# A change to a kernel

A Trainium2 kernel in Tile for eight cores. Each change is traced through the code before it is run; then its result is given, and at the end why.

## The inputs

From the reference program:

~~~python
kernel_name = 'mk_prb_d1_jaxref_r4_4f3c0f'
~~~

The reference program's inputs, by name, type and shape, before any split over the cores:

~~~text
L0_attn_x: bfloat16 [8, 1024, 256]
L0_attn_Wq: bfloat16 [256, 256]
L0_attn_Wk: bfloat16 [256, 256]
L0_attn_Wv: bfloat16 [256, 256]
L0_attn_Eq: bfloat16 [129, 16]
L0_attn_Ek: bfloat16 [129, 16]
L0_attn_Ev: bfloat16 [129, 16]
L0_ffn_w_router: bfloat16 [256, 8]
L0_ffn_wi: bfloat16 [8, 256, 1024]
L0_ffn_wo: bfloat16 [8, 1024, 256]
~~~

## The kernel

This version passes the check below.

~~~python
import concourse.bass as bass
from concourse import mybir
BF = mybir.dt.bfloat16
F32 = mybir.dt.float32
I32 = mybir.dt.int32
ALU = mybir.AluOpType
ACTF = mybir.ActivationFunctionType
AX = mybir.AxisListType
RW = 32 * 192 + 64
def input_shard_spec():
    return {"L0_attn_x": (("core_a", "core_b", "hbm"), None, None)}
def kernel(tc, ins, outs):
    from contextlib import ExitStack
    nc = tc.nc
    V, S, G, PE = nc.vector, nc.scalar, nc.gpsimd, nc.tensor
    x_d = ins["L0_attn_x"]
    out = outs[0]
    def mm(o, lhsT, rhs, start=True, stop=True):
        return PE.matmul(o, lhsT=lhsT, rhs=rhs, start=start, stop=stop, skip_group_check=True)
    scr0 = nc.dram_tensor("scr0", [256, 16], BF, kind="Internal")
    scr1 = nc.dram_tensor("scr1", [256, 16], BF, kind="Internal")
    skw = {(g, s): nc.dram_tensor(f"skw{g}{s}", [128, RW], BF, kind="Internal") for g in range(4) for s in "qk"}
    es = ExitStack()
    with es:
        base = es.enter_context(tc.sbuf_pool(name="base", bufs=1))
        lgp = es.enter_context(tc.psum_pool(name="lgp", bufs=2))
        pop = es.enter_context(tc.psum_pool(name="pop", bufs=1))
        msp = es.enter_context(tc.psum_pool(name="msp", bufs=3))
        def bank(name="mb"):
            return msp.tile([128, 512], F32, name=name, tag="mb")
        mo = ExitStack()
        mpool = mo.enter_context(tc.sbuf_pool(name="mpool", bufs=1, side="right"))
        eo_ = ExitStack()
        early = eo_.enter_context(tc.sbuf_pool(name="early", bufs=1, side="right"))
        xt = base.tile([128, 8, 256], BF, name="xt")
        xv = x_d[0].rearrange("(t p) d -> p t d", p=128)
        for c in range(4):
            nc.sync.dma_start(out=xt[:, 2 * c:2 * c + 2, :], in_=xv[:, 2 * c:2 * c + 2, :])
        Er, Eb = {}, {}
        for nm in ("q", "k", "v"):
            d = ins["L0_attn_E" + nm]
            Er[nm] = early.tile([128, 16], BF, name="Er" + nm)
            nc.scalar.dma_start(out=Er[nm][:], in_=d[0:128, :])
            Eb[nm] = early.tile([128, 2, 16], BF, name="Eb" + nm)
            nc.scalar.dma_start(out=Eb[nm][:, 0, :], in_=d[0:1, :].partition_broadcast(128))
            nc.scalar.dma_start(out=Eb[nm][:, 1, :], in_=d[128:129, :].partition_broadcast(128))
        Er1q = early.tile([128, 16], BF, name="Er1q")
        nc.scalar.dma_start(out=Er1q[:], in_=ins["L0_attn_Eq"][1:129, :])
        Wraw = {}
        for nm in ("q", "k", "v"):
            Wraw[nm] = early.tile([128, 2, 256], BF, name="W" + nm)
            nc.sync.dma_start(out=Wraw[nm][:], in_=ins["L0_attn_W" + nm][:, :].rearrange("(k p) e -> p k e", p=128))
        wr = early.tile([128, 2, 8], BF, name="wr")
        nc.sync.dma_start(out=wr[:], in_=ins["L0_ffn_w_router"][:, :].rearrange("(k p) e -> p k e", p=128))
        ident = base.tile([128, 128], BF, name="ident")
        identL = base.tile([128, 128], BF, name="identL")
        identR = base.tile([128, 128], BF, name="identR")
        ones = base.tile([128, 128], BF, name="ones")
        triu = base.tile([128, 128], BF, name="triu")
        anti = base.tile([128, 128], BF, name="anti")
        iota_c = base.tile([128, 128], BF, name="iota_c")
        mneg = {s: base.tile([128, 128], BF, name="mneg" + s) for s in "qk"}
        V.memset(ones[:], 1.0)
        G.affine_select(out=ident[:], in_=ones[:], pattern=[[-1, 128]], compare_op=ALU.is_equal, fill=0.0,
                        base=0, channel_multiplier=1)
        G.affine_select(out=anti[:], in_=ones[:], pattern=[[1, 128]], compare_op=ALU.is_equal, fill=0.0,
                        base=-127, channel_multiplier=1)
        G.memset(mneg["q"][:], -1.0)
        G.memset(mneg["k"][:], -1.0)
        G.affine_select(out=mneg["q"][:], in_=mneg["q"][:], pattern=[[1, 128]], compare_op=ALU.is_ge, fill=0.0,
                        base=-127, channel_multiplier=1)
        G.affine_select(out=mneg["k"][0:64], in_=mneg["k"][0:64], pattern=[[1, 128]], compare_op=ALU.is_ge, fill=0.0,
                        base=-63, channel_multiplier=1)
        G.affine_select(out=mneg["k"][64:128], in_=mneg["k"][64:128], pattern=[[1, 128]], compare_op=ALU.is_ge,
                        fill=0.0, base=-127, channel_multiplier=1)
        G.affine_select(out=triu[:], in_=ones[:], pattern=[[1, 128]], compare_op=ALU.is_ge, fill=0.0,
                        base=0, channel_multiplier=-1)
        G.iota(iota_c[:], pattern=[[1, 128]], base=0, channel_multiplier=0, allow_small_or_imprecise_dtypes=True)
        V.memset(identL[:], 0.0)
        V.memset(identR[:], 0.0)
        V.tensor_copy(identL[0:64, 0:64], ident[0:64, 0:64])
        V.tensor_copy(identR[64:128, 64:128], ident[64:128, 64:128])
        pidx = base.tile([128, 1], I32, name="pidx")
        pmod = base.tile([128, 1], I32, name="pmod")
        rowc = base.tile([128, 2], F32, name="rowc")
        G.iota(pidx[:], pattern=[[0, 1]], base=0, channel_multiplier=1)
        V.tensor_single_scalar(pmod[:], pidx[:], 31, op=ALU.bitwise_and)
        V.tensor_scalar(rowc[:, 0:1], pmod[:], 17.0, None, op0=ALU.is_equal)
        V.tensor_scalar(rowc[:, 1:2], pmod[:], 16.0, None, op0=ALU.is_equal)
        A = {nm: base.tile([128, 4, 1024], BF, name="A" + nm) for nm in ("q0", "q1", "k0", "k1")}
        Vt = [base.tile([128, 8, 288], BF, name=f"V{i}") for i in range(2)]
        EVT = base.tile([128, 256, 16], BF, name="EVT")
        EVC = base.tile([128, 64, 2, 16], BF, name="EVC")
        OT = base.tile([128, 4, 1024], BF, name="OT")
        OTp = base.tile([128, 4, 1024], BF, name="OTp")
        TK = base.tile([128, 128], BF, name="TK")
        TQ = base.tile([128, 128], BF, name="TQ")
        NB = 3
        bqs = [base.tile([128, 4, 832], BF, name=f"bq{i}") for i in range(NB)]
        bks = [base.tile([128, 4, 832], BF, name=f"bk{i}") for i in range(NB)]
        for b in bks + bqs:
            G.memset(b[:], 0.0)
        pp_ = es.enter_context(tc.sbuf_pool(name="pp_", bufs=3))
        st_ = ExitStack()
        stp = st_.enter_context(tc.sbuf_pool(name="stp", bufs=1))
        stgs = [stp.tile([128, 64 + 16 * 192], BF, name=f"stg{i}") for i in range(3)]
        for i, s_ in enumerate(stgs):
            G.memset(s_[:], 0.0)
        st = early.tile([128, 8, 6], F32, name="st")
        mv = early.tile([128, 8, 2], F32, name="mv")
        rstd = early.tile([128, 8], F32, name="rstd")
        nmr = early.tile([128, 8], F32, name="nmr")
        epst = early.tile([128, 1], F32, name="epst")
        V.memset(epst[:], 1e-5)
        for t in range(8):
            V.bn_stats(st[:, t, :], xt[:, t, :])
            V.bn_aggr(mv[:, t, :], st[:, t, :])
        S.activation(rstd[:], mv[:, :, 1], ACTF.Ln, bias=epst[:])
        S.activation(rstd[:], rstd[:], ACTF.Exp, scale=-0.5)
        V.scalar_tensor_tensor(nmr[:], mv[:, :, 0], -1.0, rstd[:], op0=ALU.mult, op1=ALU.mult)
        xh = mpool.tile([128, 8, 256], BF, name="xh")
        xhT = early.tile([128, 2, 1024], BF, name="xhT")
        xlT = early.tile([128, 2, 1024], BF, name="xlT")
        Wp = {}
        for nm in ("q", "k"):
            Wp[nm] = early.tile([128, 2, 16, 32], BF, name="Wp" + nm)
            G.memset(Wp[nm][:], 0.0)
            for k in range(2):
                G.tensor_copy(Wp[nm][:, k, :, 0:16], Wraw[nm][:, k, :].rearrange("p (h d) -> p h d", d=16))
        Dd = {}
        for nm in ("q", "k", "v"):
            Dd[nm] = early.tile([128, 2, 16], BF, name="D" + nm)
            for i in range(2):
                V.tensor_tensor(Dd[nm][:, i, :], Er[nm][:], Eb[nm][:, i, :], op=ALU.subtract)
        Dq1 = early.tile([128, 16], BF, name="Dq1")
        V.tensor_tensor(Dq1[:], Er1q[:], Eb["q"][:, 0, :], op=ALU.subtract)
        ppt = early.tile([128, 2, 16], F32, name="ppt")
        pdf = early.tile([128, 2, 16], F32, name="pdf")
        ppr = early.tile([128, 2], F32, name="ppr")
        V.tensor_tensor(ppt[:, 0, :], Dd["q"][:, 0, :], Dd["k"][:, 0, :], op=ALU.mult)
        for a, nm in enumerate("qk"):
            V.tensor_tensor(pdf[:, a, :], Eb[nm][:, 1, :], Eb[nm][:, 0, :], op=ALU.subtract)
        V.tensor_tensor(ppt[:, 1, :], pdf[:, 0, :], pdf[:, 1, :], op=ALU.mult)
        V.reduce_sum(ppr[:], ppt[:], axis=AX.X)
        V.tensor_tensor(ppr[:, 0:1], ppr[:, 0:1], ppr[:, 1:2], op=ALU.subtract)
        Ds = early.tile([128, 2, 4, 32], BF, name="Ds")
        V.memset(Ds[:], 0.0)
        V.tensor_copy(Ds[:, 0, :, 0:16], Dd["k"][:, 1:2, :].to_broadcast([128, 4, 16]))
        V.tensor_copy(Ds[:, 1, :, 0:16], Dq1[:].unsqueeze(1).to_broadcast([128, 4, 16]))
        V.tensor_copy(Ds[:, 0, :, 17:18], ppr[:, 0:1].unsqueeze(1).to_broadcast([128, 4, 1]))
        for n, (tab, mov) in enumerate(((TK, anti), (TQ, ident))):
            tp = bank("tp")
            mm(tp[:, 0:128], Ds[:, n, :, :], mov[:])
            V.tensor_copy(tab[:], tp[:, 0:128])
        bvec = base.tile([128, 4], F32, name="bvec")
        bp = bank("bp")
        for a, nm in enumerate(("q", "k")):
            ebs = early.tile([128, 2, 4, 32], BF, name="Ebs" + nm)
            V.memset(ebs[:], 0.0)
            for i in range(2):
                V.tensor_copy(ebs[:, i, :, 0:16], Eb[nm][:, i:i + 1, :].to_broadcast([128, 4, 16]))
                mm(bp[:, 2 * a + i:2 * a + i + 1], ebs[0:1, i, :, :], ones[0:1, 0:1])
        for i in range(2):
            V.tensor_tensor(bvec[:, i:i + 1], bp[:, i:i + 1], rowc[:, 0:1], op=ALU.add)
            V.tensor_tensor(bvec[:, 2 + i:3 + i], bp[:, 2 + i:3 + i], rowc[:, 1:2], op=ALU.subtract)
        for t in range(8):
            V.tensor_scalar(xh[:, t, :], xt[:, t, :], mv[:, t, 0:1], rstd[:, t:t + 1], op0=ALU.subtract, op1=ALU.mult)
        ev = 0
        for hf in range(2):
            for k in range(2):
                tp = bank("tp")
                for tt in range(4):
                    t = hf * 4 + tt
                    mm(tp[:, tt * 128:(tt + 1) * 128], xh[:, t, k * 128:(k + 1) * 128], ident[:])
                (S.copy if k else V.tensor_copy)(xhT[:, k, hf * 512:(hf + 1) * 512], tp[:])
        def proj(g):
            for a, nm in enumerate(("k", "q")):
                b0 = 2 if nm == "k" else 0
                for hf in range(2):
                    pj = bank("pj")
                    for k in range(2):
                        mm(pj[:], Wp[nm][:, k, 4 * g:4 * g + 4, :], xhT[:, k, hf * 512:(hf + 1) * 512], k == 0, k == 1)
                    for i in range(2):
                        dst = A[nm + str(i)][:, g, hf * 512:(hf + 1) * 512]
                        bv = bvec[:, b0 + i:b0 + i + 1]
                        if i == 0:
                            S.activation(dst, pj[:], ACTF.Identity, bias=bv)
                        else:
                            V.tensor_scalar(dst, pj[:], bv, None, op0=ALU.add)
        for g in range(4):
            proj(g)
        for i in range(2):
            G.memset(Vt[i][:], 1.0)
        for t in range(8):
            pj = bank("pj")
            for k in range(2):
                mm(pj[:, 0:256], xhT[:, k, t * 128:(t + 1) * 128], Wraw["v"][:, k, :], k == 0, k == 1)
            for i in range(2):
                V.tensor_tensor(Vt[i][:, t, 0:272].rearrange("p (h d) -> p h d", d=17)[:, :, 0:16],
                                pj[:, 0:256].rearrange("p (h d) -> p h d", d=16),
                                Eb["v"][:, i:i + 1, :].to_broadcast([128, 16, 16]), op=ALU.add)
        def ev_tables():
            zt = early.tile([128, 16], BF, name="zt")
            V.memset(zt[:], 0.0)
            nc.sync.dma_start(out=scr0[0:128, :], in_=zt[:])
            nc.sync.dma_start(out=scr0[128:256, :], in_=Dd["v"][:, 0, :])
            nc.sync.dma_start(out=scr1[0:128, :], in_=Dd["v"][:, 1, :])
            nc.sync.dma_start(out=scr1[128:256, :], in_=zt[:])
            G.memset(EVC[:], 0.0)
            for i, sc in enumerate((scr0[:, :], scr1[:, :])):
                er = early.tile([128, 128, 16], BF, name="er")
                nc.sync.dma_start(out=er[:], in_=bass.AP(tensor=sc.tensor, offset=sc.offset + 16,
                                                         ap=[[16, 128], [16, 128], [1, 16]]))
                for c4 in range(4):
                    tp = bank("tp")
                    mm(tp[:], anti[:], er[:, c4 * 32:c4 * 32 + 32, :])
                    S.copy(EVT[:, i * 128 + c4 * 32:i * 128 + c4 * 32 + 32, :],
                           tp[:].rearrange("p (c d) -> p c d", d=16))
            G.tensor_copy(EVC[64:128, :, 0, :], EVT[64:128, 192:256, :])
            G.tensor_copy(EVC[0:64, :, 1, :], EVT[0:64, 0:64, :])
        slot = mpool.tile([128, 8, 8], F32, name="slot")
        prb = mpool.tile([128, 8, 8], BF, name="prb")
        def router():
            for t2 in range(4):
                tp = bank("tp")
                for tt in range(2):
                    t = t2 * 2 + tt
                    xf = early.tile([128, 256], F32, name="xf", bufs=2)
                    xl = early.tile([128, 256], BF, name="xl", bufs=2)
                    G.tensor_scalar(xf[:], xt[:, t, :], mv[:, t, 0:1], rstd[:, t:t + 1],
                                    op0=ALU.subtract, op1=ALU.mult)
                    G.tensor_tensor(xl[:], xf[:], xh[:, t, :], op=ALU.subtract)
                    for k in range(2):
                        mm(tp[:, k * 256 + tt * 128:k * 256 + (tt + 1) * 128], xl[:, k * 128:(k + 1) * 128], ident[:])
                V.tensor_copy(xlT[:, :, t2 * 256:(t2 + 1) * 256], tp[:].rearrange("p (k l) -> p k l", k=2))
            lgs = early.tile([128, 8, 8], F32, name="lgs")
            m8 = early.tile([128, 8, 8], F32, name="m8")
            rp = bank("rp")
            for t in range(8):
                for n, (src, k) in enumerate(((xhT, 0), (xhT, 1), (xlT, 0), (xlT, 1))):
                    mm(rp[:, t * 8:t * 8 + 8], src[:, k, t * 128:(t + 1) * 128], wr[:, k, :], n == 0, n == 3)
            V.tensor_copy(lgs[:], rp[:, 0:64].rearrange("p (t e) -> p t e", e=8))
            for t in range(8):
                V.max(m8[:, t, :], lgs[:, t, :])
            mk = early.tile([128, 2, 8, 8], BF, name="mk")
            for kk in range(2):
                V.tensor_tensor(mk[:, kk], lgs[:], m8[:, :, kk:kk + 1].to_broadcast([128, 8, 8]), op=ALU.is_equal)
            pr = early.tile([128, 8, 8], F32, name="pr")
            ssum = early.tile([128, 8], F32, name="ssum")
            V.tensor_tensor(pr[:], lgs[:], m8[:, :, 0:1].to_broadcast([128, 8, 8]), op=ALU.subtract)
            S.activation(pr[:], pr[:], ACTF.Exp)
            V.reduce_sum(ssum[:], pr[:], axis=AX.X)
            V.reciprocal(ssum[:], ssum[:])
            V.tensor_tensor(prb[:], pr[:], ssum[:].unsqueeze(2).to_broadcast([128, 8, 8]), op=ALU.mult)
            cp = bank("cp")
            mkf = mk[:].rearrange("p k t e -> p (k t) e")
            mm(cp[:, 0:128], triu[:], mk[:].rearrange("p k t e -> p (k t e)"), True, False)
            for s in range(15):
                mm(cp[:, (s + 1) * 8:128], ones[:], mkf[:, s:s + 1, :].to_broadcast([128, 15 - s, 8]), False, s == 14)
            cm = early.tile([128, 2, 64], F32, name="cm")
            V.tensor_tensor(cm[:], cp[:, 0:128].rearrange("p (k f) -> p k f", k=2),
                            mk[:].rearrange("p k t e -> p k (t e)"), op=ALU.mult)
            V.scalar_tensor_tensor(slot[:].rearrange("p t e -> p (t e)"), cm[:, 0, :], -1.0, cm[:, 1, :],
                                   op0=ALU.add, op1=ALU.add)
        wts = {}
        def load_wi(e):
            w = wpool.tile([128, 2, 1024], BF, name="wi")
            nc.sync.dma_start(out=w[:], in_=ins["L0_ffn_wi"][e].rearrange("(k p) f -> p k f", p=128))
            wts["i", e] = w
        def load_wo(e):
            w = wpool.tile([128, 8, 256], BF, name="wo")
            nc.sync.dma_start(out=w[:], in_=ins["L0_ffn_wo"][e].rearrange("(k p) f -> p k f", p=128))
            wts["o", e] = w
        def moe():
            DT = mpool2.tile([128, 8, 1024], BF, name="DT")
            eo = mpool2.tile([128, 8, 256], BF, name="eo")
            hst = mpool2.tile([128, 4, 8, 128], BF, name="hst")
            sprs = mpool2.tile([128, 8], F32, name="sprs")
            for eb in range(2):
                for e in range(4 * eb, 4 * eb + 4):
                    load_wi(e)
                    De = wpool.tile([128, 8, 128], BF, name="De")
                    for t in range(8):
                        G.tensor_scalar(De[:, t, :], iota_c[:], slot[:, t, e:e + 1], None, op0=ALU.is_equal)
                    gp = bank("gp")
                    for k in range(2):
                        for t in range(8):
                            mm(gp[:, k * 128:(k + 1) * 128], xh[:, t, k * 128:(k + 1) * 128], De[:, t, :], t == 0, t == 7)
                    for t in range(8):
                        mm(gp[:, 256:257], De[:, t, :], prb[:, t, e:e + 1], t == 0, t == 7)
                    ein = wpool.tile([128, 2, 128], BF, name="ein")
                    V.tensor_copy(ein[:], gp[:, 0:256].rearrange("p (k c) -> p k c", k=2))
                    V.tensor_copy(sprs[:, e:e + 1], gp[:, 256:257])
                    yield
                    for hf in range(2):
                        tp = bank("tp")
                        for tt in range(4):
                            mm(tp[:, tt * 128:(tt + 1) * 128], De[:, hf * 4 + tt, :], ident[:])
                        V.tensor_copy(DT[:, e, hf * 512:(hf + 1) * 512], tp[:])
                        yield
                    wi = wts["i", e]
                    for hf in range(2):
                        hp = bank("hp")
                        for ff in range(4):
                            f = hf * 4 + ff
                            for k in range(2):
                                mm(hp[:, ff * 128:(ff + 1) * 128], wi[:, k, f * 128:(f + 1) * 128], ein[:, k, :],
                                   k == 0, k == 1)
                        V.tensor_copy(hst[:, e % 4, hf * 4:hf * 4 + 4, :], hp[:].rearrange("p (f c) -> p f c", f=4))
                        yield
                for e2 in range(4):
                    S.activation(hst[:, e2], hst[:, e2], ACTF.Gelu_apprx_tanh)
                for e in range(4 * eb, 4 * eb + 4):
                    load_wo(e)
                    ep = bank("ep")
                    for f in range(8):
                        mm(ep[:, 0:256], hst[:, e % 4, f, :], wts["o", e][:, f, :], f == 0, f == 7)
                    V.tensor_scalar(eo[:, e, :], ep[:, 0:256], sprs[:, e:e + 1], None, op0=ALU.mult)
                    yield
            for t in range(8):
                fp = bank("fp")
                for e in range(8):
                    mm(fp[:, 0:256], DT[:, e, t * 128:(t + 1) * 128], eo[:, e, :], e == 0, e == 7)
                V.tensor_tensor(xt[:, t, :], fp[:, 0:256], xt[:, t, :], op=ALU.add)
                yield
        stn = [0]
        def tables():
            for g in range(4):
                for s in "qk":
                    src = A["k0"] if s == "q" else A["q0"]
                    tab = TQ if s == "q" else TK
                    for jp in range(2):
                        stg = stgs[stn[0] % 3]
                        stn[0] += 1
                        for th in range(2):
                            kb = [bank("kb") for _ in range(2)]
                            for tt in range(4):
                                T = th * 4 + tt
                                for jj in range(2):
                                    rows = slice(32 * (2 * jp + jj), 32 * (2 * jp + jj) + 32)
                                    mm(kb[jj][:, tt * 128:(tt + 1) * 128], src[rows, g, 128 * T:128 * T + 128], tab[rows, :])
                            for jj in range(2):
                                for tt in range(4):
                                    n = 64 + (jj * 8 + th * 4 + tt) * 192
                                    c = 127
                                    V.scalar_tensor_tensor(stg[:, n:n + 128], mneg[s][:],
                                                           kb[jj][:, tt * 128 + c:tt * 128 + c + 1],
                                                           kb[jj][:, tt * 128:tt * 128 + 128], op0=ALU.mult, op1=ALU.add)
                            yield
                        d = skw[g, s]
                        if jp == 0:
                            nc.sync.dma_start(out=d[:, 0:64 + 16 * 192], in_=stg[:])
                        else:
                            nc.sync.dma_start(out=d[:, 64 + 16 * 192:RW], in_=stg[:, 64:])
                if g < NB:
                    load_b(0, g)
        def skew(d, p0, j0, nj, T0, nT, d0, n):
            a = d[:, :]
            off = a.offset + p0 * (RW - 1) + 63 + (j0 * 8 + T0) * 192 + d0
            return bass.AP(tensor=a.tensor, offset=off, ap=[[RW - 1, 64], [8 * 192, nj], [192, nT], [1, n]])
        bsel = {}
        def load_b(hf, g):
            i = (hf * 4 + g) % NB
            bsel[hf, g] = (bqs[i], bks[i])
            for s, b in (("q", bqs[i]), ("k", bks[i])):
                d = skw[g, s]
                for h in range(2):
                    ps = slice(64 * h, 64 * h + 64)
                    for j in range(4):
                        nc.sync.dma_start(out=b[ps, j, 64 * h:64 * h + 768].rearrange("p (t c) -> p t c", c=192),
                                          in_=skew(d, 64 * h, j, 1, 4 * hf, 4, 64 * h, 192)[:, 0])
                if s == "q" and hf == 0:
                    nc.sync.dma_start(out=b[0:64, :, 768:832], in_=skew(d, 0, 0, 4, 4, 1, 0, 64)[:, :, 0])
                if s == "q" and hf == 1:
                    nc.sync.dma_start(out=b[64:128, :, 0:64], in_=skew(d, 64, 0, 4, 3, 1, 192, 64)[:, :, 0])
        PW = {}
        def step(g, hf, T, po, first, last):
            lo = hf * 512
            dl = 128 * T
            Tl = T - 4 * hf
            P = pp_.tile([128, 4, 512], BF, name="P")
            bd = min(max(dl + 64, lo), lo + 512)
            pieces = [(i, a, b) for i, a, b in ((0, lo, bd), (1, bd, lo + 512)) if b > a]
            diag = 0 <= Tl < 4
            left = T > 0 and 1 <= Tl <= 4
            right = T < 7 and -1 <= Tl <= 2
            if diag or left or right:
                bq, bk = bsel[hf, g]
            for pair in range(2):
                lg = lgp.tile([128, 2, 512], F32, name="lg", tag="lg")
                js = [(jj, pair * 2 + jj) for jj in range(2)]
                for jj, j in js:
                    rows = slice(32 * j, 32 * j + 32)
                    for n, (i, a, b) in enumerate(pieces):
                        mm(lg[:, jj, a - lo:b - lo], A[f"k{i}"][rows, g, dl:dl + 128], A[f"q{i}"][rows, g, a:b], n == 0, False)
                for jj, j in js:
                    if diag:
                        o = lg[:, jj, dl - lo:dl - lo + 128]
                        mm(o, ident[:], bq[:, j, 192 * Tl + 64:192 * Tl + 192], False, False)
                        mm(o, bk[:, j, 192 * Tl + 64:192 * Tl + 192], ident[:], False, True)
                    if left:
                        mm(lg[:, jj, dl - 64 - lo:dl - lo], identL[:], bq[:, j, 192 * Tl:192 * Tl + 64], False, False)
                    if right:
                        mm(lg[:, jj, dl + 128 - lo:dl + 192 - lo], identR[:], bq[:, j, 192 * Tl + 192:192 * Tl + 256], False, False)
                for jj, j in js:
                    if left:
                        mm(lg[0:64, jj, dl - 64 - lo:dl - lo], bk[:, j, 192 * Tl:192 * Tl + 64], ident[:, 64:128], False, True)
                    if right:
                        mm(lg[64:128, jj, dl + 128 - lo:dl + 192 - lo], bk[:, j, 192 * Tl + 192:192 * Tl + 256],
                           ident[:, 0:64], False, True)
                S.activation(P[:, pair * 2:pair * 2 + 2, :], lg[:], ACTF.Exp, scale=0.25)
            if diag:
                G.tensor_copy(PW["d"][:, Tl, g, :, :], P[:, :, dl - lo:dl - lo + 128])
            if left:
                G.tensor_copy(PW["c"][0:64, Tl - 1, g, :, :], P[0:64, :, dl - 64 - lo:dl - lo])
            if right:
                G.tensor_copy(PW["c"][64:128, Tl + 1, g, :, :], P[64:128, :, dl + 128 - lo:dl + 192 - lo])
            for j in range(4):
                h = 4 * g + j
                for pi, (i, a, b) in enumerate(pieces):
                    mm(po[32 * j:32 * j + 32, a - lo:b - lo], Vt[i][:, T, h * 17:h * 17 + 32],
                       P[:, j, a - lo:b - lo], first and pi == 0, last)
        def run(hf, g, Ts, partial):
            po = pop.tile([128, 512], F32, name="po")
            for n, T in enumerate(Ts):
                step(g, hf, T, po, n == 0, n == len(Ts) - 1)
                yield
            lo = hf * 512
            if partial:
                V.tensor_copy(OTp[:, g, lo:lo + 512], po[:])
            else:
                V.tensor_tensor(OT[:, g, lo:lo + 512], po[:], OTp[:, g, lo:lo + 512], op=ALU.add)
        def rel_v(hf, rvp):
            RV = rvp.tile([64, 128, 16], BF, name="RV")
            RVT = rvp.tile([128, 64, 16], BF, name="RVT")
            pd = PW["d"][:].rearrange("p t g j l -> p (t g j) l")
            pc = PW["c"][:].rearrange("p t g j l -> p (t g j) l")
            for b in range(4):
                rb = bank("rb")
                rv4 = rb[0:64, :].rearrange("p (h i d) -> p h i d", h=2, i=16)
                for i in range(16):
                    mm(rv4[:, :, i, :], pc[:, :, b * 16 + i], EVC[:, b * 16 + i, :, :], i == 0, False)
                for h in range(2):
                    for i in range(16):
                        pl = h * 64 + b * 16 + i
                        mm(rv4[:, h, i, :], pd[:, :, pl], EVT[:, 64 + pl, :], False, h == 1 and i == 15)
                V.tensor_copy(RV[:].rearrange("p (h b i) d -> p h b i d", h=2, b=4)[:, :, b], rv4)
            for dh in range(2):
                tb = bank("tb")
                for d8 in range(8):
                    mm(tb[:, d8 * 64:(d8 + 1) * 64], RV[:, :, dh * 8 + d8], ident[0:64, 0:64])
                V.tensor_copy(RVT[:, :, dh * 8:dh * 8 + 8], tb[:].rearrange("p (d x) -> p x d", d=8))
            return RVT
        def finalize(hf, RVT, mine, fin):
            for tl in range(4):
                t = hf * 4 + tl
                tp = bank("tp")
                for g in range(4):
                    mm(tp[:, g * 128:(g + 1) * 128], OT[:, g, t * 128:(t + 1) * 128], ident[:])
                tv = tp[:].rearrange("p (h d) -> p h d", d=32)
                rc = fin.tile([128, 16, 1], F32, name="rc", bufs=2)
                nm_ = fin.tile([128, 16, 16], F32, name="nm_", bufs=2)
                V.reciprocal(rc[:], tv[:, :, 16:17])
                V.tensor_tensor(nm_[:], tv[:, :, 0:16], RVT[:, tl * 16:(tl + 1) * 16, :], op=ALU.add)
                V.tensor_tensor(nm_[:], nm_[:], rc[:].to_broadcast([128, 16, 16]), op=ALU.mult)
                V.tensor_tensor(mine[:, tl, :], nm_[:].rearrange("p h d -> p (h d)"), xt[:, t, :], op=ALU.add)
        def send(hf, mine, every):
            with tc.collective(replica_groups=[list(range(8))], shared_outs=[every[:]], sems=1) as cc:
                (recv,) = cc.sems
                cc.remote_dma_broadcast_einops(every[:].rearrange("p r t d -> p r (t d)"),
                                               mine[:].rearrange("p t d -> p (t d)"),
                                               remote_sem=recv, repeat="R p f -> S p R f")
                cc.wait_inc(recv, 16, acquire=[every[:]])
            for r in range(8):
                (nc.sync if r % 2 == 0 else nc.scalar).dma_start(
                    out=out[r, hf * 512:(hf + 1) * 512].rearrange("(t p) d -> p t d", p=128), in_=every[:, r])
        def chain(*gens):
            for gen in gens:
                yield from gen
        def advance(gen, n):
            for _ in range(n):
                if next(gen, "end") == "end":
                    return False
            return True
        tg = tables()
        advance(tg, 4)
        ev_tables()
        A_ = chain(*[run(hf, g, (5, 6, 7) if hf == 0 else (0, 1, 2), True) for g in range(4) for hf in range(2)])
        n = 0
        mg = None
        while advance(A_, 1):
            n += 1
            advance(tg, 2)
            if n == 8:
                router()
                eo_.close()
                mpool2 = mo.enter_context(tc.sbuf_pool(name="mpool2", bufs=1, side="right", reuse_waits="tile"))
                wpool = mo.enter_context(tc.sbuf_pool(name="wpool", bufs=2, side="right", reuse_waits="tile"))
                mg = moe()
            if n > 10:
                advance(mg, 1)
        while advance(tg, 1):
            pass
        st_.close()
        pw_ = es.enter_context(tc.sbuf_pool(name="pw_", bufs=1))
        PWt = {"d": pw_.tile([128, 4, 4, 4, 128], BF, name="PWd"), "c": pw_.tile([128, 4, 4, 4, 64], BF, name="PWc")}
        PW.update(PWt)
        G.memset(PW["c"][64:128, 0], 0.0)
        for g in range(4):
            for _ in run(0, g, (4, 3, 2, 1, 0), False):
                advance(mg, 4)
            if g + NB < 4:
                load_b(0, g + NB)
            elif g + NB < 8:
                load_b(1, g + NB - 4)
        while advance(mg, 1):
            pass
        mo.close()
        fin = es.enter_context(tc.sbuf_pool(name="fin", bufs=1, side="right"))
        mines = [fin.tile([128, 4, 256], BF, name=f"mine{h}") for h in range(2)]
        everys = [fin.tile([128, 8, 4, 256], BF, name=f"every{h}") for h in range(2)]
        RVT = rel_v(0, fin)
        G.memset(PW["c"][64:128, 0], 0.0)
        finalize(0, RVT, mines[0], fin)
        send(0, mines[0], everys[0])
        G.memset(PW["c"][0:64, 3], 0.0)
        for g in range(4):
            for _ in run(1, g, (3, 4, 5, 6, 7), False):
                pass
            if g + NB < 4:
                load_b(1, g + NB)
        RVT = rel_v(1, fin)
        finalize(1, RVT, mines[1], fin)
        send(1, mines[1], everys[1])
~~~

## The check

Each version is built for the chip and then run in the instruction-level simulator with its race detector on. The run must end, and the outputs must be finite and agree with the reference within bounds. A version can fail by a data race, a semaphore race, a deadlock, NaN or inf, wrong values, a read of memory that it has not written, or a refusal by the build. The simulator fills memory that was never written with NaN and refuses most reads of bytes that still belong to an earlier tile. Tile gives a tile its slot at its first write; tiles of one tag take their slots in the order in which the code first writes them, while other ready work may be reordered; a deadlock over slots is found when the kernel is built.

## Change 1, to the kernel above

~~~diff
--- before.py
+++ after.py
@@ -98,14 +98,18 @@
         NB = 3
         bqs = [base.tile([128, 4, 832], BF, name=f"bq{i}") for i in range(NB)]
         bks = [base.tile([128, 4, 832], BF, name=f"bk{i}") for i in range(NB)]
-        for b in bks + bqs:
-            G.memset(b[:], 0.0)
+        for b in bks:
+            V.memset(b[64:128, :, 0:64], 0.0)
+            V.memset(b[0:64, :, 768:832], 0.0)
         pp_ = es.enter_context(tc.sbuf_pool(name="pp_", bufs=3))
         st_ = ExitStack()
         stp = st_.enter_context(tc.sbuf_pool(name="stp", bufs=1))
         stgs = [stp.tile([128, 64 + 16 * 192], BF, name=f"stg{i}") for i in range(3)]
-        for i, s_ in enumerate(stgs):
-            G.memset(s_[:], 0.0)
+        for s_ in stgs:
+            V.memset(s_[:, 0:64], 0.0)
+            V.memset(s_[:, 64:].rearrange("p (n c) -> p n c", c=192)[:, :, 128:192], 0.0)
+        for i in range(2):
+            V.memset(Vt[i][:], 1.0)
         st = early.tile([128, 8, 6], F32, name="st")
         mv = early.tile([128, 8, 2], F32, name="mv")
         rstd = early.tile([128, 8], F32, name="rstd")
@@ -187,10 +191,7 @@
                             S.activation(dst, pj[:], ACTF.Identity, bias=bv)
                         else:
                             V.tensor_scalar(dst, pj[:], bv, None, op0=ALU.add)
-        for g in range(4):
-            proj(g)
-        for i in range(2):
-            G.memset(Vt[i][:], 1.0)
+        proj(0)
         for t in range(8):
             pj = bank("pj")
             for k in range(2):
@@ -366,9 +367,8 @@
                 d = skw[g, s]
                 for h in range(2):
                     ps = slice(64 * h, 64 * h + 64)
-                    for j in range(4):
-                        nc.sync.dma_start(out=b[ps, j, 64 * h:64 * h + 768].rearrange("p (t c) -> p t c", c=192),
-                                          in_=skew(d, 64 * h, j, 1, 4 * hf, 4, 64 * h, 192)[:, 0])
+                    nc.sync.dma_start(out=b[ps, :, 64 * h:64 * h + 768].rearrange("p j (t c) -> p j t c", c=192),
+                                      in_=skew(d, 64 * h, 0, 4, 4 * hf, 4, 64 * h, 192))
                 if s == "q" and hf == 0:
                     nc.sync.dma_start(out=b[0:64, :, 768:832], in_=skew(d, 0, 0, 4, 4, 1, 0, 64)[:, :, 0])
                 if s == "q" and hf == 1:
@@ -410,11 +410,11 @@
                            ident[:, 0:64], False, True)
                 S.activation(P[:, pair * 2:pair * 2 + 2, :], lg[:], ACTF.Exp, scale=0.25)
             if diag:
-                G.tensor_copy(PW["d"][:, Tl, g, :, :], P[:, :, dl - lo:dl - lo + 128])
+                G.tensor_copy(PW["d"][:, :, Tl, g, :].rearrange("p l j -> p j l"), P[:, :, dl - lo:dl - lo + 128])
             if left:
-                G.tensor_copy(PW["c"][0:64, Tl - 1, g, :, :], P[0:64, :, dl - 64 - lo:dl - lo])
+                G.tensor_copy(PW["c"][0:64, :, Tl - 1, g, :].rearrange("p l j -> p j l"), P[0:64, :, dl - 64 - lo:dl - lo])
             if right:
-                G.tensor_copy(PW["c"][64:128, Tl + 1, g, :, :], P[64:128, :, dl + 128 - lo:dl + 192 - lo])
+                G.tensor_copy(PW["c"][64:128, :, Tl + 1, g, :].rearrange("p l j -> p j l"), P[64:128, :, dl + 128 - lo:dl + 192 - lo])
             for j in range(4):
                 h = 4 * g + j
                 for pi, (i, a, b) in enumerate(pieces):
@@ -431,24 +431,26 @@
             else:
                 V.tensor_tensor(OT[:, g, lo:lo + 512], po[:], OTp[:, g, lo:lo + 512], op=ALU.add)
         def rel_v(hf, rvp):
-            RV = rvp.tile([64, 128, 16], BF, name="RV")
+            RV = OTp[0:64, :, hf * 512:hf * 512 + 512]
             RVT = rvp.tile([128, 64, 16], BF, name="RVT")
-            pd = PW["d"][:].rearrange("p t g j l -> p (t g j) l")
-            pc = PW["c"][:].rearrange("p t g j l -> p (t g j) l")
+            pd = PW["d"][:].rearrange("p l t g j -> p l (t g j)")
+            pc = PW["c"][:].rearrange("p l t g j -> p l (t g j)")
             for b in range(4):
                 rb = bank("rb")
                 rv4 = rb[0:64, :].rearrange("p (h i d) -> p h i d", h=2, i=16)
                 for i in range(16):
-                    mm(rv4[:, :, i, :], pc[:, :, b * 16 + i], EVC[:, b * 16 + i, :, :], i == 0, False)
+                    mm(rv4[:, :, i, :], pc[:, b * 16 + i, :], EVC[:, b * 16 + i, :, :], i == 0, False)
                 for h in range(2):
                     for i in range(16):
                         pl = h * 64 + b * 16 + i
-                        mm(rv4[:, h, i, :], pd[:, :, pl], EVT[:, 64 + pl, :], False, h == 1 and i == 15)
-                V.tensor_copy(RV[:].rearrange("p (h b i) d -> p h b i d", h=2, b=4)[:, :, b], rv4)
+                        mm(rv4[:, h, i, :], pd[:, pl, :], EVT[:, 64 + pl, :], False, h == 1 and i == 15)
+                for h in range(2):
+                    V.tensor_copy(RV.rearrange("p g (e h b i) -> p h b i g e", h=2, b=4, i=16)[:, h, b],
+                                  rv4[:, h].rearrange("p i (g e) -> p i g e", e=4))
             for dh in range(2):
                 tb = bank("tb")
                 for d8 in range(8):
-                    mm(tb[:, d8 * 64:(d8 + 1) * 64], RV[:, :, dh * 8 + d8], ident[0:64, 0:64])
+                    mm(tb[:, d8 * 64:(d8 + 1) * 64], RV[:, (dh * 8 + d8) // 4, (d8 % 4) * 128:(d8 % 4) * 128 + 128], ident[0:64, 0:64])
                 V.tensor_copy(RVT[:, :, dh * 8:dh * 8 + 8], tb[:].rearrange("p (d x) -> p x d", d=8))
             return RVT
         def finalize(hf, RVT, mine, fin):
@@ -482,53 +484,55 @@
                 if next(gen, "end") == "end":
                     return False
             return True
+        ev_tables()
+        A_ = [run(hf, g, (5, 6, 7) if hf == 0 else (0, 1, 2), True) for g in range(4) for hf in range(2)]
         tg = tables()
-        advance(tg, 4)
-        ev_tables()
-        A_ = chain(*[run(hf, g, (5, 6, 7) if hf == 0 else (0, 1, 2), True) for g in range(4) for hf in range(2)])
+        advance(tg, 8)
         n = 0
-        mg = None
-        while advance(A_, 1):
-            n += 1
-            advance(tg, 2)
-            if n == 8:
+        for g in range(4):
+            if g < 3:
+                proj(g + 1)
+            for _ in chain(A_[2 * g], A_[2 * g + 1]):
+                n += 1
+                if n > 2:
+                    advance(tg, 2 if n > 6 or n < 4 else 1)
+            if g == 2:
                 router()
-                eo_.close()
-                mpool2 = mo.enter_context(tc.sbuf_pool(name="mpool2", bufs=1, side="right", reuse_waits="tile"))
-                wpool = mo.enter_context(tc.sbuf_pool(name="wpool", bufs=2, side="right", reuse_waits="tile"))
-                mg = moe()
-            if n > 10:
-                advance(mg, 1)
         while advance(tg, 1):
             pass
         st_.close()
+        eo_.close()
+        mpool2 = mo.enter_context(tc.sbuf_pool(name="mpool2", bufs=1, side="right", reuse_waits="tile"))
+        wpool = mo.enter_context(tc.sbuf_pool(name="wpool", bufs=2, side="right", reuse_waits="tile"))
         pw_ = es.enter_context(tc.sbuf_pool(name="pw_", bufs=1))
-        PWt = {"d": pw_.tile([128, 4, 4, 4, 128], BF, name="PWd"), "c": pw_.tile([128, 4, 4, 4, 64], BF, name="PWc")}
-        PW.update(PWt)
-        G.memset(PW["c"][64:128, 0], 0.0)
+        PW.update({"d": pw_.tile([128, 128, 4, 4, 4], BF, name="PWd"), "c": pw_.tile([128, 64, 4, 4, 4], BF, name="PWc")})
+        G.memset(PW["c"][64:128, :, 0], 0.0)
+        mg = moe()
+        fin = es.enter_context(tc.sbuf_pool(name="fin", bufs=1, side="left"))
         for g in range(4):
             for _ in run(0, g, (4, 3, 2, 1, 0), False):
-                advance(mg, 4)
+                advance(mg, 2)
             if g + NB < 4:
                 load_b(0, g + NB)
             elif g + NB < 8:
                 load_b(1, g + NB - 4)
-        while advance(mg, 1):
-            pass
-        mo.close()
-        fin = es.enter_context(tc.sbuf_pool(name="fin", bufs=1, side="right"))
-        mines = [fin.tile([128, 4, 256], BF, name=f"mine{h}") for h in range(2)]
-        everys = [fin.tile([128, 8, 4, 256], BF, name=f"every{h}") for h in range(2)]
         RVT = rel_v(0, fin)
-        G.memset(PW["c"][64:128, 0], 0.0)
-        finalize(0, RVT, mines[0], fin)
-        send(0, mines[0], everys[0])
-        G.memset(PW["c"][0:64, 3], 0.0)
+        G.memset(PW["c"][64:128, :, 0], 0.0)
+        G.memset(PW["c"][0:64, :, 3], 0.0)
         for g in range(4):
-            for _ in run(1, g, (3, 4, 5, 6, 7), False):
-                pass
+            for n, _ in enumerate(run(1, g, (3, 4, 5, 6, 7), False)):
+                advance(mg, 2)
+                if g == 2 and n == 0:
+                    while advance(mg, 1):
+                        pass
+                    mo.close()
+                    fin2 = es.enter_context(tc.sbuf_pool(name="fin2", bufs=1, side="right"))
+                    mines = [fin2.tile([128, 4, 256], BF, name=f"mine{h}") for h in range(2)]
+                    everys = [fin2.tile([128, 8, 4, 256], BF, name=f"every{h}") for h in range(2)]
+                    finalize(0, RVT, mines[0], fin2)
+                    send(0, mines[0], everys[0])
             if g + NB < 4:
                 load_b(1, g + NB)
         RVT = rel_v(1, fin)
-        finalize(1, RVT, mines[1], fin)
+        finalize(1, RVT, mines[1], fin2)
         send(1, mines[1], everys[1])
~~~

### Trace

**1. The diff, hunk by hunk.**
- Fills: `bqs` lose their memset. `bks` get two corner memsets, `stgs` get head and gap memsets, and the `Vt` memset moves early to Vector.
- Projection: `for g in range(4): proj(g)` becomes `proj(0)`.
- `load_b`: four DMAs per half become one over all j.
- `PW`: the layout becomes `[128, l, t, g, j]`, in the copies, in `rel_v` and in the memsets.
- `rel_v`: `RV` now lives in `OTp[0:64, :, hf*512:...]`.
- Driver: `ev_tables()` comes first, then `advance(tg, 8)`, a loop over g with `proj(g + 1)`, and new trips of `tg`. `eo_` closes later, `moe` is spread over both halves, and `fin` is left while `fin2` is right.

**2. Are all read bytes of `bq` and `bk` written?** Per half, `load_b` fills `[0:64, 0:768]` and `[64:128, 64:832]`. For `bk` the rest is `[64:128, 0:64]` and `[0:64, 768:832]`, exactly the two memsets. For `bq`, diag reads columns 64 to 767, all loaded. Left with Tl=4 happens only at hf=0, T=4, columns 768:832; `s == "q" and hf == 0` loads the lower half. Right with Tl=-1 happens only at hf=1, T=3, columns 0:64; the hf=1 extra DMA loads partitions 64:128. The corners left raw are never operands, so zero times NaN does not arise here.

**3. Staging.** Each 192 block takes 128 columns from `stg[:, n:n + 128]` with n = 64 + k*192. The gap 128:192 and the head 0:64 are memset. All 3136 columns are defined before the DMA.

**4. The merged DMA.** Source: `[RW-1,64],[1536,4],[192,4],[1,192]`. Destination: 64 partitions, j step 832, t step 192. For p=0, j=3, T=7, c=191 the index is 63+31*192+191 = 6206, below 6208. Partitions come from dim 0 only. The values match the four former DMAs.

**5. `Vt`.** The ones are written on Vector before the additions into columns 0:272. The highest read is 15*17+32 = 287 of 288. This is in order.

**6. Does each `tables()` trip find its projection?** The generator yields inside `for th`: 2 s x 2 jp x 2 th = 8 yields per g. Yields 1–8 are g=0, 9–16 g=1, 17–24 g=2 and 25–32 g=3. The work of a yield precedes it. `advance(tg, 8)` ends on yield 8, and `proj(0)` covers it.

Loop g=0 issues `proj(1)`, then six trips (two runs of three T). `if n > 2: advance(tg, 2 if n > 6 or n < 4 else 1)` gives n=3: 2, n=4: 1, n=5: 1, n=6: 1, so the count is 13. Yields 9–13 are g=1, which has been written.

Loop g=1 issues `proj(2)`, then n=7..12 with 2 each: 15, 17, 19, 21, 23, 25. Yield 17 opens g=2 at n=8, which has been written. Yield 25 at n=12 opens g=3.

**7. What does yield 25 read?** g=3, s="q", jp=0, th=0: `src = A["k0"]`, and `mm(kb[jj][...], src[rows, g, 128 * T:128 * T + 128], tab[rows, :])` with rows 0:32 and 32:64, g=3, tokens 0 to 511. The only writer of `A["k0"][:, 3, :]` is `proj(3)`, through `dst = A[nm + str(i)][:, g, ...]`. That call is `proj(g + 1)` at the top of loop g=2, after n=12. `A` has no memset.

Could the scheduler put the writer first? The read is traced first, so the later write is a write-after-read and must wait for it. The tile already has its slot from `proj(0)`, so nothing at slot level blocks the read. The bytes lie in `base`, opened first and never reused, so they hold the NaN fill.

**8. Is the count off by one somewhere?** The first `next` on a fresh generator returns at yield 1, and eight calls return at yield 8. The ninth performs the g=0 DMA and `load_b(0, 0)`, then g=1 work up to yield 9. The sum 8+5+12 = 25 stands, one more than the 24 that `proj(2)` covers.

**9. Does the value matter?** `V.scalar_tensor_tensor(stg[:, n:n + 128], ...)` takes it into `stg`, then into `skw[3, "q"]`. `load_b(0, 3)` puts it in `bq`, where an identity matmul adds it to the logits, and Exp carries it to the output. It is not masked.

**10. `rel_v`.** Per partition, `RV` has 4 x 512 = 2048 elements, equal to 128 x 16. The write index is d = 4g+e at column e*128 + h*64 + b*16 + i. The read `RV[:, d // 4, (d % 4) * 128:...]` matches. `OTp` half hf was last read by the four `run(hf, g, ..., False)` calls, issued earlier.

**11. `PW`.** In hf=0 right writes slots 1..3 and slot 0 is memset; left writes 0..3. In hf=1 right writes 0..3, left writes 0..2, and `[0:64, :, 3]` is memset. The indices agree with `rel_v`.

**12. Space in the second phase, bytes per partition.** Left: base 117504 plus four 32-byte small tiles = 117632; pp_ 12288; pw_ 24576; RVT 2048; total 156544. Right: mpool 4480; mpool2 16384+4096+8192+32 = 28704; wpool 2*10752 = 21504; total 54688. The sum is 211232, against about 208 KiB. It fits by about 1,600. `fin2` needs 36864+128+2048 = 39040, less than the 54688 freed. PSUM stays 4+1+3 = 8 banks.

**13. `moe` and `finalize`.** `moe` has 40+8+8 = 56 yields. It is drained at g=2, n=0 before `mo.close()` and `finalize(0, ...)`, so `xt` is updated first. No `bank` tile spans a yield, so no slot cycle shows. `RVT` is rewritten only after `finalize(0)`.

**14. Weighing.** Space, the `rel_v` layout and the DMA merge hold. One certain fault remains: table work for group 3 reads `A["k0"]` group 3 before `proj(3)` writes it, on every schedule. The forecast is a failure as a read of never-written memory. The same fault could be reported as NaN on the way, as those bytes hold the NaN fill, but the read is the first thing met.

Verdict before the run: it reads memory that it has not written, or goes out of bounds (chance of passing: 4 in 100).

### Result

The version read memory that it had not written, or went out of bounds.

~~~text
concourse.bass_interp.WorkerFailure: Worker process crashed during simulation: 1 (exit code 1), 2 (exit code 1), 3 (exit code 1), 4 (exit code 1), 5 (exit code 1), 6 (exit code 1), 7 (exit code 1), 8 (exit code 1)
Worker 1 raised RuntimeError: Attempt to read data for sbuf tensor Ak0_174 (id: 32) accessed memory that's uninitialized
(The other workers' errors are in this exception's `raised`, and on stderr.)
~~~

## Trying a fix

Steps 6 to 8 found this: "sbuf tensor Ak0_174" is `A["k0"]`, read in group 3 by yield 25 at n=12, before `proj(3)`. The trips through n=12 must total at most 24, so n=7 should take one instead of two.

~~~diff
--- before.py
+++ after.py
@@ -496,5 +496,5 @@
                 n += 1
                 if n > 2:
-                    advance(tg, 2 if n > 6 or n < 4 else 1)
+                    advance(tg, 2 if n > 7 or n < 4 else 1)
             if g == 2:
                 router()
~~~

The totals become 13 at n=6, 14 at n=7 and 24 at n=12, so yield 25 comes at n=13, after `proj(3)`. Yield 17 moves to n=9, still after `proj(2)`. Loop g=2 has room for the last eight yields and the closing DMA. No tile or space total changes. The remaining risk is a second fault in the later phase, where space fits by about 1,600 bytes per partition and `finalize(0, ...)` runs inside an open generator. Chance of passing: 84 in 100.

The patched version passed the check.

The pass confirms that the total of 24 at n=12 keeps every table read behind its projection in the simulator; the patched version was not run on a chip. The patch cures the fault and keeps the change's interleaving: it drops one advance of `tg` at n=7, so yield 15 and each later yield come one call later, and nothing of the change is given up. The pass covers all hunks together and proves none alone.

## Why change 1 failed

The rule comes from the code and the message: each group's projection must be issued before its table work, because Tile orders a read only against the writes traced before it and makes a later write wait. In the passing kernel `for g in range(4): proj(g)` stood ahead of all table work. By the code a chip would be harmed too (not run): leftover bytes would enter `skw` and, through `bq`, the logits.

The trace in hindsight. Steps 6 to 8 decided it, and they hold. Step 13 is false in "It is drained at g=2, n=0": two advances per trip use the 56 yields in 28 trips, 20 in the first half and 8 in the second, and the generator ends on the 29th, at g=1, n=3; the loop at g=2 finds nothing left. Its conclusion about `xt` holds. The patched version's pass settles for the simulator the merged DMA, the corner fills, the `PW` and `RV` layouts and the fit in space. No second fault was named, and none showed.

To carry over. When producers called once per group are interleaved with a generator that consumes them, sum the yields trip by trip and compare each running total with the last group already produced; one yield too many at a boundary is a read before any write.
